# Rescheduling of the side jobs in the softmax attention stage: two fixed job slots per unit on the tensor, scalar and vector engines

A Trainium2 kernel in raw Bass, reviewed for correctness before it was run.

## The reference

~~~python
import numpy as np
import jax
import jax.numpy as jnp
def _softmax(x, axis=-1):
    return jax.nn.softmax(x, axis=axis)
def _gelu(x):
    return jax.nn.gelu(x, approximate=True)
def _silu(x):
    return jax.nn.silu(x)
def _sigmoid(x):
    return jax.nn.sigmoid(x)
def _layernorm(x, axis=-1, eps=1e-05):
    m = jnp.mean(x, axis=axis, keepdims=True)
    v = jnp.var(x, axis=axis, keepdims=True)
    return (x - m) / jnp.sqrt(v + eps)
def _scatter_add(tgt, idx, src, axis=0):
    return tgt.at[idx].add(src)
def _segment_sum(src, seg, n):
    return jax.ops.segment_sum(src, seg, n)
kernel_name = 'mk_hybrid_d1_jaxref_r4_a1b8cd'
def setup_inputs(seed: int=0):
    np.random.seed(seed)
    _w = jnp.asarray
    def _L0_attn_a_setup():
        import jax, jax.numpy as jnp
        import numpy as np
        DIM = 256
        H = 16
        HD = DIM // H
        EPS_DENOM = 1e-06
        EPS_LN = 1e-05
        key = jax.random.key(seed)
        ks = jax.random.split(key, 8)
        B, N = (4, 1024)
        s = 1.0 / np.sqrt(DIM)
        return {'x': jax.random.normal(ks[0], (B, N, DIM), dtype=jnp.float32), 'Wq': jax.random.normal(ks[1], (DIM, DIM), dtype=jnp.float32) * s, 'bq': jnp.zeros((DIM,), dtype=jnp.float32), 'Wk': jax.random.normal(ks[2], (DIM, DIM), dtype=jnp.float32) * s, 'bk': jnp.zeros((DIM,), dtype=jnp.float32), 'Wv': jax.random.normal(ks[3], (DIM, DIM), dtype=jnp.float32) * s, 'bv': jnp.zeros((DIM,), dtype=jnp.float32), 'gamma': jnp.ones((DIM,), dtype=jnp.float32), 'beta': jnp.zeros((DIM,), dtype=jnp.float32)}
    _L0_attn_a_in = _L0_attn_a_setup()
    def _L0_attn_b_setup():
        import math
        import jax, jax.numpy as jnp
        import numpy as np
        NUM_BUCKETS = 32
        MAX_DISTANCE = 128
        HEADS = 8
        DIM_HEAD = 64
        def _relative_position_bucket(rel_pos, num_buckets=NUM_BUCKETS, max_distance=MAX_DISTANCE):
            n = jnp.maximum(-rel_pos, 0)
            max_exact = num_buckets // 2
            is_small = n < max_exact
            val_if_large = max_exact + (jnp.log(jnp.maximum(n, 1).astype(jnp.float32) / max_exact) / math.log(max_distance / max_exact) * (num_buckets - max_exact)).astype(jnp.int32)
            val_if_large = jnp.minimum(val_if_large, num_buckets - 1)
            return jnp.where(is_small, n, val_if_large)
        key = jax.random.key(seed)
        ks = jax.random.split(key, 5)
        b, n, dim = (2, 512, 256)
        inner = HEADS * DIM_HEAD
        return {'x': jax.random.normal(ks[0], (b, n, dim), dtype=jnp.float32), 'Wq': jax.random.normal(ks[1], (dim, inner), dtype=jnp.float32) * dim ** (-0.5), 'Wkv': jax.random.normal(ks[2], (dim, 2 * inner), dtype=jnp.float32) * dim ** (-0.5), 'Wo': jax.random.normal(ks[3], (inner, dim), dtype=jnp.float32) * inner ** (-0.5), 'bo': jnp.zeros((dim,), dtype=jnp.float32), 'rel_emb': jax.random.normal(ks[4], (NUM_BUCKETS, HEADS), dtype=jnp.float32) * 0.02}
    _L0_attn_b_in = _L0_attn_b_setup()
    def _L0_ffn_setup():
        import jax, jax.numpy as jnp
        import numpy as np
        B, S, D = (2, 256, 256)
        E, K, F, FS = (8, 2, 128, 256)
        key = jax.random.key(seed)
        ks = jax.random.split(key, 9)
        s = lambda k, shape, fan: jax.random.normal(k, shape, jnp.float32) * fan ** (-0.5)
        return {'x': jax.random.normal(ks[0], (B, S, D), jnp.float32), 'Wr': s(ks[1], (D, E), D), 'Wg': s(ks[2], (E, D, F), D), 'Wu': s(ks[3], (E, D, F), D), 'Wd': s(ks[4], (E, F, D), F), 'Sg': s(ks[5], (D, FS), D), 'Su': s(ks[6], (D, FS), D), 'Sd': s(ks[7], (FS, D), FS), 'expert_bias': jnp.zeros((E,), jnp.float32)}
    _L0_ffn_in = _L0_ffn_setup()
    _d = {'L0_attn_a_x': _L0_attn_a_in['x'], 'L0_attn_a_Wq': _L0_attn_a_in['Wq'], 'L0_attn_a_bq': _L0_attn_a_in['bq'], 'L0_attn_a_Wk': _L0_attn_a_in['Wk'], 'L0_attn_a_bk': _L0_attn_a_in['bk'], 'L0_attn_a_Wv': _L0_attn_a_in['Wv'], 'L0_attn_a_bv': _L0_attn_a_in['bv'], 'L0_attn_a_gamma': _L0_attn_a_in['gamma'], 'L0_attn_a_beta': _L0_attn_a_in['beta'], 'L0_attn_b_Wq': _L0_attn_b_in['Wq'], 'L0_attn_b_Wkv': _L0_attn_b_in['Wkv'], 'L0_attn_b_Wo': _L0_attn_b_in['Wo'], 'L0_attn_b_bo': _L0_attn_b_in['bo'], 'L0_attn_b_rel_emb': _L0_attn_b_in['rel_emb'], 'L0_ffn_Wr': _L0_ffn_in['Wr'], 'L0_ffn_Wg': _L0_ffn_in['Wg'], 'L0_ffn_Wu': _L0_ffn_in['Wu'], 'L0_ffn_Wd': _L0_ffn_in['Wd'], 'L0_ffn_Sg': _L0_ffn_in['Sg'], 'L0_ffn_Su': _L0_ffn_in['Su'], 'L0_ffn_Sd': _L0_ffn_in['Sd'], 'L0_ffn_expert_bias': _L0_ffn_in['expert_bias']}
    _x0 = _d['L0_attn_a_x']
    _d['L0_attn_a_x'] = jax.random.normal(jax.random.fold_in(jax.random.key(seed), 1), (4, 1024, 256), dtype=_x0.dtype)
    del _x0
    return _d
def reference(L0_attn_a_x, L0_attn_a_Wq, L0_attn_a_bq, L0_attn_a_Wk, L0_attn_a_bk, L0_attn_a_Wv, L0_attn_a_bv, L0_attn_a_gamma, L0_attn_a_beta, L0_attn_b_Wq, L0_attn_b_Wkv, L0_attn_b_Wo, L0_attn_b_bo, L0_attn_b_rel_emb, L0_ffn_Wr, L0_ffn_Wg, L0_ffn_Wu, L0_ffn_Wd, L0_ffn_Sg, L0_ffn_Su, L0_ffn_Sd, L0_ffn_expert_bias):
    def _L0_attn_a_ref(x, Wq, bq, Wk, bk, Wv, bv, gamma, beta):
        import jax, jax.numpy as jnp
        import numpy as np
        DIM = 256
        H = 16
        HD = DIM // H
        EPS_DENOM = 1e-06
        EPS_LN = 1e-05
        B, N, C = x.shape
        q = (x @ Wq.T + bq).reshape(B, N, H, HD)
        k = (x @ Wk.T + bk).reshape(B, N, H, HD)
        v = (x @ Wv.T + bv).reshape(B, N, H, HD)
        q = jax.nn.relu(q)
        k = jax.nn.relu(k)
        kv = jnp.einsum('bnhd,bnhp->bhdp', k, v)
        k_sum = k.sum(axis=1)
        denom = jnp.einsum('bnhd,bhd->bnh', q, k_sum)
        denom = jnp.maximum(denom, EPS_DENOM)[..., None]
        ctx = jnp.einsum('bnhd,bhdp->bnhp', q, kv)
        out = (ctx / denom).reshape(B, N, C)
        y = out + x
        mu = y.mean(axis=-1, keepdims=True)
        var = y.var(axis=-1, keepdims=True)
        return (y - mu) / jnp.sqrt(var + EPS_LN) * gamma + beta
    def _L0_attn_b_ref(x, Wq, Wkv, Wo, bo, rel_emb):
        import math
        import jax, jax.numpy as jnp
        import numpy as np
        NUM_BUCKETS = 32
        MAX_DISTANCE = 128
        HEADS = 8
        DIM_HEAD = 64
        def _relative_position_bucket(rel_pos, num_buckets=NUM_BUCKETS, max_distance=MAX_DISTANCE):
            n = jnp.maximum(-rel_pos, 0)
            max_exact = num_buckets // 2
            is_small = n < max_exact
            val_if_large = max_exact + (jnp.log(jnp.maximum(n, 1).astype(jnp.float32) / max_exact) / math.log(max_distance / max_exact) * (num_buckets - max_exact)).astype(jnp.int32)
            val_if_large = jnp.minimum(val_if_large, num_buckets - 1)
            return jnp.where(is_small, n, val_if_large)
        b, n, dim = x.shape
        h, d = (HEADS, DIM_HEAD)
        scale = d ** (-0.5)
        bias_scale = d ** 0.5
        q = x @ Wq
        kv = x @ Wkv
        k, v = jnp.split(kv, 2, axis=-1)
        def to_heads(t):
            return t.reshape(b, n, h, d).transpose(0, 2, 1, 3)
        q, k, v = (to_heads(q) * scale, to_heads(k), to_heads(v))
        sim = jnp.einsum('bhid,bhjd->bhij', q, k)
        pos = jnp.arange(n)
        rel_pos = pos[None, :] - pos[:, None]
        buckets = _relative_position_bucket(rel_pos)
        bias = rel_emb[buckets]
        bias = bias.transpose(2, 0, 1)[None] * bias_scale
        sim = sim + bias
        causal_mask = jnp.triu(jnp.ones((n, n), dtype=bool), k=1)
        sim = jnp.where(causal_mask, -jnp.finfo(sim.dtype).max, sim)
        attn = jax.nn.softmax(sim, axis=-1)
        out = jnp.einsum('bhij,bhjd->bhid', attn, v)
        out = out.transpose(0, 2, 1, 3).reshape(b, n, h * d)
        return out @ Wo + bo
    def _L0_ffn_ref(x, Wr, Wg, Wu, Wd, Sg, Su, Sd, expert_bias):
        import jax, jax.numpy as jnp
        import numpy as np
        B, S, D = (2, 256, 256)
        E, K, F, FS = (8, 2, 128, 256)
        b, s, d = x.shape
        xf = x.reshape(-1, d)
        T = xf.shape[0]
        logits = xf @ Wr + expert_bias
        top_v, top_i = jax.lax.top_k(logits, K)
        probs = jax.nn.softmax(top_v, axis=-1)
        rw = jnp.zeros_like(logits).at[jnp.arange(T)[:, None], top_i].set(probs)
        gate = jnp.einsum('td,edf->tef', xf, Wg)
        up = jnp.einsum('td,edf->tef', xf, Wu)
        h = jax.nn.silu(gate) * up
        eo = jnp.einsum('tef,efd->ted', h, Wd)
        out = jnp.einsum('te,ted->td', rw, eo)
        out = out + jax.nn.silu(xf @ Sg) * (xf @ Su) @ Sd
        return out.reshape(b, s, d)
    x = L0_attn_a_x
    x = x + _L0_attn_a_ref(_layernorm(x, axis=-1), L0_attn_a_Wq, L0_attn_a_bq, L0_attn_a_Wk, L0_attn_a_bk, L0_attn_a_Wv, L0_attn_a_bv, L0_attn_a_gamma, L0_attn_a_beta)
    x = x + _L0_ffn_ref(_layernorm(x, axis=-1), L0_ffn_Wr, L0_ffn_Wg, L0_ffn_Wu, L0_ffn_Wd, L0_ffn_Sg, L0_ffn_Su, L0_ffn_Sd, L0_ffn_expert_bias)
    x = x + _L0_attn_b_ref(_layernorm(x, axis=-1), L0_attn_b_Wq, L0_attn_b_Wkv, L0_attn_b_Wo, L0_attn_b_bo, L0_attn_b_rel_emb)
    x = x + _L0_ffn_ref(_layernorm(x, axis=-1), L0_ffn_Wr, L0_ffn_Wg, L0_ffn_Wu, L0_ffn_Wd, L0_ffn_Sg, L0_ffn_Su, L0_ffn_Sd, L0_ffn_expert_bias)
    return x
_drawn_inputs = setup_inputs
def setup_inputs(seed=0):
    import zlib
    import numpy as np
    out = dict(_drawn_inputs(seed))
    spreads = {'L0_attn_a_bq': (0.0, 2.0),
     'L0_attn_a_bk': (0.0, 2.0),
     'L0_attn_a_bv': (0.0, 0.1),
     'L0_attn_a_gamma': (1.0, 0.2),
     'L0_attn_a_beta': (0.0, 0.1),
     'L0_attn_b_bo': (0.0, 0.1),
     'L0_ffn_expert_bias': (0.0, 0.1)}
    factors = {'L0_attn_b_rel_emb': 5.368}
    for name, (base, spread) in spreads.items():
        noise = np.random.default_rng([zlib.crc32(name.encode()), seed]).standard_normal(out[name].shape)
        drawn = base * np.exp(spread * noise) if base else spread * noise
        out[name] = jnp.asarray(drawn.astype(out[name].dtype))
    for name, factor in factors.items():
        out[name] = (out[name] * factor).astype(out[name].dtype)
    return out
~~~

## The kernel before

This version passed the check below.

Parts that the change does not touch are left out, as marked.

~~~python
import math
from contextlib import ExitStack
import numpy as np
import concourse.bass as bass
from concourse import mybir
F32 = mybir.dt.float32
F32R = mybir.dt.float32r
U32 = mybir.dt.uint32
ALU = mybir.AluOpType
ACT = mybir.ActivationFunctionType
AX = mybir.AxisListType
P = 128
D = 256
DB = D // P
B, N = 4, 1024
T = B * N // P
CT = 4
CW = CT * P
NCH = T // CT
EPS_LN = 1e-5
E, F, FS = 8, 128, 256
NSH = FS // F
NFB = NSH + E
FBW = 2 * D + D
# ... lines 25 to 31 left out
class Mem:
    def __init__(self, nc, ctx, tag):
        self.nc, self.ctx, self.tag, self.sems = nc, ctx, tag, []
    def sb(self, name, shape, dt=F32):
        return self.ctx.enter_context(self.nc.sbuf_tensor(f"{self.tag}_{name}", shape, dt))
    def ps(self, name, shape, dt=F32):
        return self.ctx.enter_context(self.nc.psum_tensor(f"{self.tag}_{name}", shape, dt))
    def sem(self, name):
        self.sems.append(self.nc.alloc_semaphore(name=f"{self.tag}_{name}"))
# ... lines 41 to 44 left out
def ffn_stage(nc, tag, x_sb, c, dram, out_view=None):
    with ExitStack() as ctx:
        m = Mem(nc, ctx, tag)
        RAW = 4
# ... lines 49 to 111 left out
        with nc.Block() as block:
# ... lines 113 to 322 left out
            def _(dve):
# ... lines 324 to 339 left out
                STEPS = 14
# ... lines 341 to 470 left out
H_A = 16
HD_A = D // H_A
HB_A = P // HD_A
BC = N // CW
BT = N // P
KVW = P + 2 + P
EPS_DEN = 1e-6
def linear_attention_stage(nc, x_sb, c, dram):
    with ExitStack() as ctx:
# ... lines 480 to 538 left out
        with nc.Block() as block:
# ... lines 540 to 548 left out
            def _(pe):
# ... lines 550 to 567 left out
                def keys_values(t, i, fresh):
                    if not fresh:
                        pe.wait_ge(kv_lo_done, (t - 1) * 2)
                    ps = p_ps[i % 2]
                    nc.tensor.matmul(ps[:], pick[:], bkv[:], start=True, stop=False)
                    cols = slice((i % CT) * P, (i % CT + 1) * P)
                    for d in range(DB):
# ... lines 575 to 594 left out
                def body(b, first, last):
                    n, t = b * BC, b * BT
                    transposes(n, 0, first)
                    queries(n, 0)
# ... lines 599 to 615 left out
            def _(act):
# ... lines 617 to 641 left out
                nc.scalar.copy(bkv[0:1, :], bkv_raw[:]).then_inc(w_hi_done, 1)
                norm(0, 0, True)
                def body(b, first, last):
                    n, t = b * BC, b * BT
                    split_xt(n, 0)
                    norm(n + 1, 1, first)
# ... lines 648 to 658 left out
                    nc.scalar.copy(mix_hi[:], mix[:]).then_inc(mix_hi_done, 1)
                    for h in range(BC):
                        act.wait_ge(yrstd_done, n + (h + 1))
                        if not (first and h == 0):
# ... lines 663 to 666 left out
                        if h == 0 and not last:
                            norm(n + BC, 0, False)
                sequences(act, body)
            @block.vector
            def _(dve):
# ... lines 672 to 700 left out
                nc.vector.memset(v2[:, :, :, P:P + 2].bitcast(F32), 1.0).then_inc(set_up, 1)
                ln_stats(0, True)
                dve.wait_ge(zeroed, 3)
                for r in (0, 32):
# ... lines 705 to 711 left out
                def body(b, first, last):
                    n, t = b * BC, b * BT
                    split_xt(n, 0)
                    ln_stats(n + 1, False)
# ... lines 716 to 722 left out
                    if not last:
                        ln_stats(n + BC, False)
                    dve.wait_ge(kvacc_done, t + BT)
                    if not first:
                        dve.wait_ge(mix_lo_done, b)
                    for j in range(DB):
                        dve.wait_ge(part_done, b * DB + (j + 1))
                        nc.vector.tensor_tensor(kv_sum[:, j, :], kv_ps[j][:, 0:P], kv_part[:, j, :], ALU.add).then_inc(mix_step, 1)
                        nc.vector.tensor_scalar(mix[:, j, P:P + HB_A], head_of[:], kv_ps[j][:, P:P + 1], None, ALU.mult).then_inc(mix_step, 1)
                    dve.wait_ge(mix_step, b * 6 + 4)
                    for j in range(DB):
                        nc.vector.tensor_tensor(mix[:, j, 0:P], kv_sum[:, j, :], head_mask[:], ALU.mult).then_inc(mix_step, 1)
                    dve.wait_ge(mix_hi_done, b + 1)
                    nc.vector.tensor_tensor(mix_lo[:], mix[:], mix_hi[:].bitcast(F32), ALU.subtract).then_inc(mix_lo_done, 1)
                    for h in range(BC):
                        for g in range(CT // 2):
                            i = h * CT + g * 2
                            s = (t + i) // 2 if isinstance(t, int) else b * (BT // 2) + i // 2
                            for k in range(2):
                                dve.wait_ge(cx_ready, t + (i + k + 1))
                                nc.vector.tensor_scalar(den[:, k], cx_ps[k][:, :, P:P + HB_A], EPS_DEN, None, ALU.max).then_inc(out_step, 1)
                            dve.wait_ge(out_step, s * 3 + 2)
                            nc.vector.reciprocal(rden[:], den[:]).then_inc(out_step, 1)
# ... lines 746 to 765 left out
            def _(pool):
# ... lines 767 to 779 left out
                def split_q(n, c_):
                    for o in range(DB):
                        pool.wait_ge(q_hi_done, n * DB + (o + 1))
                        nc.gpsimd.tensor_tensor(q_lo[:, c_, o, :], qf[:, o, :], q_hi[:, c_, o, :].bitcast(F32), ALU.subtract).then_inc(q_lo_done, 1)
                ln_rstd(0, True)
                pool.wait_ge(small_in, 16 * 5)
                def body(b, first, last):
                    n = b * BC
                    ln_rstd(n + 1, False)
                    split_q(n, 0)
                    split_q(n + 1, 1)
                    if not last:
                        ln_rstd(n + BC, False)
                    for h in range(BC):
                        rstd_of(n + h, ymv, yveps, yrstd, ymr, ynmr, ymv_done, ypool_step, yrstd_done, yn_done, first and h == 0)
                        u = (n + h) * CT
# ... lines 796 to 807 left out
H_B, HD_B = 8, 64
INNER = H_B * HD_B
NPAIR = H_B // 2
NU = BT // 2
UNITS = H_B * NU
BUCKETS, MAX_DIST = 32, 128
NEAR = 2 * P
SPAN = 3 * P
MASKED = -1e30
SCALE_B = HD_B ** -0.5
LOWEST = -3e38
def softmax_attention_stage(nc, x_sb, c, dram):
    with ExitStack() as ctx:
# ... lines 821 to 823 left out
        WQKV = DB * 3 * INNER
        w_hi = m.sb("w_hi", [P, DB, 3 * INNER], F32R)
        w_lo = m.sb("w_lo", [P, DB, 3 * INNER], F32R)
        wo_hi = m.sb("wo_hi", [P, NPAIR, D], F32R)
        wo_lo = m.sb("wo_lo", [P, NPAIR, D], F32R)
        bo = m.sb("bo", [P, 2 * D], F32R)
        pick = m.sb("pick", [P, P], F32R)
# ... lines 831 to 837 left out
        xn = m.sb("xn", [P, CT, D])
        xt_hi = m.sb("xt_hi", [P, BC, DB, CW], F32R)
        xt_lo = m.sb("xt_lo", [P, BC, DB, CW], F32R)
        q2 = m.sb("q2", [P, 2, 2, N], F32R)
        kn_hi = m.sb("kn_hi", [P, N], F32R)
# ... lines 843 to 862 left out
        band_dram = nc.dram_tensor("band_scratch", (H_B, P, SPAN), F32, kind="Internal").ap()
# ... lines 864 to 867 left out
        w_in, small_in, zeroed, set_up = m.sem("w_in"), m.sem("small_in"), m.sem("zeroed"), m.sem("set_up")
        w_hi_done, w_lo_done = m.sem("w_hi_done"), m.sem("w_lo_done")
        rel_done, band_ready, band_done, band_out, bias_in = (m.sem(s) for s in ("rel_done", "band_ready", "band_done", "band_out", "bias_in"))
        stats_done, mv_done, pool_step, rstd_done, xn_done = (m.sem(s) for s in ("stats_done", "mv_done", "pool_step", "rstd_done", "xn_done"))
        j_ready, job_hi, j_done = m.sem("j_ready"), m.sem("job_hi"), m.sem("j_done")
        k_in = [m.sem(f"k_in{s}") for s in range(2)]
        s_ready, mx_step, nmx_done, exp_done, rsum_done = (m.sem(s) for s in ("s_ready", "mx_step", "nmx_done", "exp_done", "rsum_done"))
        pt_ready, pt_hi_done, pt_lo_done, pv_done = (m.sem(s) for s in ("pt_ready", "pt_hi_done", "pt_lo_done", "pv_done"))
        o_out, o_step, o_done = m.sem("o_out"), m.sem("o_step"), m.sem("o_done")
        TRI = [u * (u + 1) // 2 for u in range(NU + 1)]
        BANKS = H_B * TRI[NU]
        STATS_AT, RSTD_AT, NORM_AT = (UNITS - 11, UNITS - 9), (UNITS - 10, UNITS - 8), (UNITS - 9, UNITS - 8)
        def unit(k):
            return k // NU, k % NU
        def banks_before(b, k):
            return b * BANKS + ((k // NU) * TRI[NU] + TRI[k % NU])
        def bank_of(k, i):
            h, u = unit(k)
            return pt_ps[(h * TRI[NU] + TRI[u] + i) % 2]
        def jobs_at(k, first, last):
            p, r = k // (2 * NU), k % (2 * NU)
            if p % 2 == 0:
                new = [("v", p // 2, i) for i in range(NU)]
            else:
                new = [("x", n, d) for n in range(BC) for d in range(DB)] if p == NPAIR - 1 and not last else []
            y = [("y", p - 1, u) for u in range(NU)] if not (first and p == 0) else [None] * NU
            ahead = not (last and p == NPAIR - 1)
            kq = [(kind, p + 1, i) if ahead else None for kind in "kq" for i in range(BC)]
            out = {0: new[0:2] + [y[1]], 1: new[2:4], 3: [kq[0], y[2]], 4: [kq[1], y[3], kq[2]], 5: [kq[3]], 7: [("y", p, 0)]}.get(r, [])
            return [j for j in out if j]
        def splits(jobs):
            return sum(j[0] != "y" for j in jobs)
        PRO = [("x", n, d) for n in range(BC) for d in range(DB)] + [(kind, NPAIR, n) for kind in "kq" for n in range(BC)]
        JOBS = [sum((jobs_at(k, f, False) for k in range(UNITS)), []) for f in (True, False)]
        def plan(b, first, last):
            at = len(PRO) if first else b * len(JOBS[1]) + (len(PRO) + len(JOBS[0]) - len(JOBS[1]))
            split_at = b * splits(JOBS[1]) + len(PRO)
            steps, n, ns = [], 0, 0
            number = {("y", a - NPAIR, u): at + (JOBS[1].index(("y", a, u)) - len(JOBS[1])) for a in (NPAIR - 2, NPAIR - 1) for u in range(NU)
                      if not first and ("y", a, u) in JOBS[1]}
            for k in range(UNITS):
                steps.append([])
                for j in jobs_at(k, first, last):
                    number[j] = at + n
                    steps[-1].append((j, at + n, split_at + ns))
                    n, ns = n + 1, ns + (j[0] != "y")
            return steps, number
        LAST, LAST_NUMBER = plan(B - 1, False, True)
        TAIL_AT = (B - 1) * len(JOBS[1]) + (len(PRO) + len(JOBS[0]) - len(JOBS[1])) + sum(len(s) for s in LAST)
        TAIL = [(("y", NPAIR - 1, u), TAIL_AT + u - 1) for u in range(1, NU)]
        def sequences(eng, body):
            body(0, True, False)
            with loop(nc, eng, 1, B - 1) as b:
                body(b, False, False)
            body(B - 1, False, True)
        def after(b, k):
            return (b, k + 1) if k < UNITS - 1 else (b + 1, 0)
        def before(b, k):
            return (b, k - 1) if k else (b - 1, UNITS - 1)
        with nc.Block() as block:
            @block.sync
            def _(sp):
                sp.dma_start(w_raw[:, :WQKV], dram["w_qkv_b"]).then_inc(w_in, 16)
                sp.dma_start(w_raw[:, WQKV:], dram["w_o_b"]).then_inc(w_in, 16)
                for tile, name in ((bo_raw, "b_o_b"), (rel[:], "rel_emb"), (by_dist[:], "by_dist")):
                    sp.dma_start(tile, dram[name]).then_inc(small_in, 16)
                for h in range(H_B):
                    sp.wait_ge(band_done, h + 1)
                    sp.dma_start(band_dram[h], band[h]).then_inc(band_out, 16)
                sp.wait_ge(band_out, 16 * H_B)
                for h in range(H_B):
                    skewed = bass.AP(tensor=band_dram.tensor, offset=h * P * SPAN + P - 1, ap=[[SPAN - 1, P], [1, NEAR]])
                    sp.dma_start(bias[:, h, :], skewed).then_inc(bias_in, 16)
                def spread(g, number, fresh):
                    sp.wait_ge(j_done, number + 1)
                    for s in range(2):
                        if not fresh:
                            sp.wait_ge(s_ready, g * (4 * NU) + 2 * NU * (s - 1))
                        rows = slice(s * HD_B, (s + 1) * HD_B)
                        for dst, src in ((k_hi2, kn_hi), (k_lo2, kn_lo)):
                            for half in range(2):
                                sp.dma_start(dst[half * HD_B:(half + 1) * HD_B, s, :].bitcast(F32), src[rows, :].bitcast(F32)).then_inc(k_in[s], 16)
                spread(0, PRO.index(("k", NPAIR, BC - 1)), True)
                def body(b, first, last):
                    _, number = plan(b, first, last)
                    for p in range(1, NPAIR + (not last)):
                        spread(b * NPAIR + p, number["k", p, BC - 1], False)
                sequences(sp, body)
            @block.tensor
            def _(pe):
                three = lambda x, y: ((x[0], y[0]), (x[0], y[1]), (x[1], y[0]))
                xt, w = (xt_hi, xt_lo), (w_hi, w_lo)
                def scores(b, k, t, q_number, fresh):
                    K = b * UNITS + k
                    h, u = unit(k)
                    s = h % 2
                    if u == 0 and t == 0:
                        if s == 0:
                            pe.wait_ge(j_done, q_number + 1)
                        pe.wait_ge(k_in[s], (b * NPAIR + h // 2) * 64 + 64)
                    if not fresh:
                        pe.wait_ge(exp_done, K * 2 + (t - 1))
# ... lines 970 to 976 left out
                def turn(b, k, i, fresh):
                    u = unit(k)[1]
                    nb = banks_before(b, k) + i
                    if i == 0:
                        pe.wait_ge(exp_done, (b * UNITS + k) * 2 + 2)
                    if not fresh:
                        pe.wait_ge(pt_lo_done, nb - 1)
                    bank = bank_of(k, i)
                    for a in range(2):
                        kt = 2 * i + a
                        for t in range(2):
                            src = zeros[:] if kt > 2 * u + t else prob[:, k % 2, t, kt * P:(kt + 1) * P]
                            last = nc.tensor.transpose(bank[:, a, t * P:(t + 1) * P], src, c.ident[:])
                    last.then_inc(pt_ready, 1)
                def product(b, k, i, v_number, fresh):
                    u = unit(k)[1]
                    pe.wait_ge(pt_lo_done, banks_before(b, k) + (i + 1))
                    if i == 0 and not fresh:
                        pe.wait_ge(o_out, (b * UNITS + k) * 3)
                    if v_number is not None:
                        pe.wait_ge(j_done, v_number + 1)
                    for a in range(2):
# ... lines 999 to 1002 left out
                    if i == u:
                        pe.wait_ge(rsum_done, b * UNITS + k + 1)
                        for t in range(2):
                            last = nc.tensor.transpose(o_ps[:, (2 + t) * P:(3 + t) * P], rsum[:, k % 2, t:t + 1].to_broadcast([P, P]), c.ident[:])
                        last.then_inc(pv_done, 1)
                def job(b, j, number):
                    kind, a, i = j
                    if not (isinstance(number, int) and number == 0):
                        pe.wait_ge(j_done, number)
                    if kind == "x":
                        pe.wait_ge(xn_done, (b + 1) * (BC * CT) + (a + 1) * CT)
                        for t in range(CT):
                            last = nc.tensor.transpose(j_ps[:, t * P:(t + 1) * P], xn[:, t, i * P:(i + 1) * P], c.ident[:])
                    if kind in "kq":
                        lo = (INNER if kind == "k" else 0) + (a % NPAIR) * P
                        terms = [(ww[:, d, lo:lo + P], xx[:, i, d, :]) for d in range(DB) for ww, xx in three(w, xt)]
                        for n, (ww, xx) in enumerate(terms):
                            last = nc.tensor.matmul(j_ps[:], ww, xx, start=(n == 0), stop=(n == len(terms) - 1))
                    if kind == "v":
                        lo = 2 * INNER + a * D
                        for t in range(2):
# ... lines 1024 to 1026 left out
                            for n, (xx, ww) in enumerate(terms):
                                last = nc.tensor.matmul(j_ps[:, t * D:(t + 1) * D], xx, ww, start=(n == 0), stop=(n == len(terms) - 1))
                    if kind == "y":
                        pe.wait_ge(o_done, (b * NPAIR + a) * NU + (i + 1))
                        pair = a % NPAIR
                        if pair == 0:
                            nc.tensor.matmul(j_ps[:], pick[:], bo[:], start=True, stop=False)
                        for t in range(2):
                            cols = slice((2 * i + t) * P, (2 * i + t + 1) * P)
                            for n, (oo, ww) in enumerate(three((o_hi, o_lo), (wo_hi, wo_lo))):
                                last = nc.tensor.matmul(j_ps[:, t * D:(t + 1) * D], oo[:, cols], ww[:, pair, :],
                                                        start=(n == 0 and pair > 0), stop=(n == 2 and (pair > 0 or t == 1)))
                    last.then_inc(j_ready, 1)
                pe.wait_ge(rel_done, 1)
                pe.wait_ge(small_in, 48)
                for h in range(H_B):
                    if h >= 4:
                        pe.wait_ge(band_done, h - 3)
                    lo = (h // 2 % 2) * CW
                    nc.tensor.matmul(s_ps[h % 2][:, lo:lo + SPAN], rel_wide[:, h, :], by_dist[:], start=True, stop=True).then_inc(band_ready, 1)
                pe.wait_ge(w_lo_done, 3)
                pe.wait_ge(set_up, 2)
                for i, j in enumerate(PRO):
                    job(-1, j, i)
                pe.wait_ge(band_done, H_B)
                for t in range(2):
                    scores(0, 0, t, len(PRO) - 1, True)
                def body(b, first, last):
                    steps, number = plan(b, first, last)
                    for k in range(UNITS):
                        jobs = list(steps[k])
                        if not (last and k == UNITS - 1):
                            for t in range(2):
                                scores(*after(b, k), t, number.get(("q", (k + 1) // (2 * NU), BC - 1)), False)
                        u = unit(k)[1]
                        pb, pk = before(b, k)
                        ph, pu = unit(pk) if not (first and k == 0) else (0, -1)
                        for i in range(max(u, pu) + 1):
                            if i <= pu:
                                product(pb, pk, i, number["v", ph // 4, i] if ph % 4 == 0 and i == pu else None, first and k == 1)
                            if i <= u:
                                turn(b, k, i, first and banks_before(0, k) + i < 2)
                            if jobs:
                                job(b, *jobs.pop(0)[:2])
                        for j in jobs:
                            job(b, *j[:2])
                sequences(pe, body)
                for i in range(NU):
                    product(B - 1, UNITS - 1, i, None, False)
                for j, number in TAIL:
                    job(B - 1, j, number)
            @block.scalar
            def _(act):
                def norm(n):
                    act.wait_ge(rstd_done, n + 1)
                    for j in range(CT):
                        nc.scalar.activation(xn[:, j:j + 1, :], x_sb[:, dyn(n * CT + j), :], ACT.Identity,
                                             bias=nmr[:, j:j + 1], scale=rstd[:, j:j + 1]).then_inc(xn_done, 1)
                def job(b, j, number, fresh=False):
                    kind, a, i = j
                    if kind == "y":
                        return
                    act.wait_ge(j_ready, number + 1)
                    cols = slice(i * CW, (i + 1) * CW)
                    if kind == "x":
                        last = nc.scalar.copy(xt_hi[:, a, i, :], j_ps[:])
                    if kind == "k":
                        if not fresh:
                            for s in range(2):
                                act.wait_ge(k_in[s], (b * NPAIR + a) * 64)
                        last = nc.scalar.copy(kn_hi[:, cols], j_ps[:])
                    if kind == "q":
# ... lines 1099 to 1103 left out
                    last.then_inc(job_hi, 1)
                def exps(b, k, t, fresh):
                    keys = (2 * unit(k)[1] + t + 1) * P
                    act.wait_ge(nmx_done, (b * UNITS + k) * 2 + (t + 1))
                    if not fresh:
                        act.wait_ge(pt_ready, banks_before(*before(b, k)))
# ... lines 1110 to 1114 left out
                def out(b, k, fresh):
                    K = b * UNITS + k
                    u = unit(k)[1]
                    s = unit(k)[0] % 2
                    rows = slice(s * HD_B, (s + 1) * HD_B)
                    act.wait_ge(pv_done, K + 1)
                    if s == 0 and not fresh:
                        act.wait_ge(o_done, b * (NPAIR * NU) + (unit(k)[0] // 2 - 1) * NU + (u + 1))
                    nc.scalar.copy(oa[rows, u, :], o_ps[0:HD_B, 0:2 * P]).then_inc(o_out, 1)
                    nc.scalar.copy(ob[rows, u, :], o_ps[HD_B:P, 0:2 * P]).then_inc(o_out, 1)
                    nc.scalar.copy(rb[rows, u, :], o_ps[rows, 2 * P:]).then_inc(o_out, 1)
                act.wait_ge(w_in, 32)
                nc.scalar.copy(w_hi[:].rearrange("p d n -> p (d n)"), w_raw[:, :WQKV]).then_inc(w_hi_done, 1)
                nc.scalar.copy(wo_hi[:].rearrange("p g n -> p (g n)"), w_raw[:, WQKV:]).then_inc(w_hi_done, 1)
                act.wait_ge(zeroed, 2)
                act.wait_ge(small_in, 48)
                nc.scalar.copy(bo[0:1, :], bo_raw).then_inc(w_hi_done, 1)
                norm(0)
                for i, j in enumerate(PRO):
                    job(-1, j, i, True)
                    if i == DB - 1:
                        norm(1)
                act.wait_ge(w_lo_done, 3)
                for t in range(2):
                    exps(0, 0, t, True)
                def body(b, first, last):
                    steps, _ = plan(b, first, last)
                    for k in range(UNITS):
                        jobs = list(steps[k])
                        more = not (last and k == UNITS - 1)
                        u = unit(k)[1]
                        pu = unit(before(b, k)[1])[1] if not (first and k == 0) else -1
                        if more:
                            exps(*after(b, k), 0, first and k == 0)
                        for i in range(max(u, pu) + 1):
                            if i <= u:
                                split_pt(b, k, i)
                            if jobs:
                                job(b, *jobs.pop(0)[:2])
                            if i == 0 and more:
                                exps(*after(b, k), 1, first and k == 0)
                            if i == pu:
                                out(*before(b, k), first and k <= 2 * NU)
                        for j in jobs:
                            job(b, *j[:2])
                        if not last and k in NORM_AT:
                            norm((b + 1) * BC + NORM_AT.index(k))
                sequences(act, body)
                out(B - 1, UNITS - 1, False)
            @block.vector
            def _(dve):
                def ln_stats(n, fresh):
                    if not fresh:
                        dve.wait_ge(rstd_done, n)
                    for j in range(CT):
                        nc.vector.bn_stats(stats[:, j, :], x_sb[:, dyn(n * CT + j), :]).then_inc(stats_done, 1)
                    wait_apart(nc, dve, c, stats_done, n * CT + CT)
                    for j in range(CT):
                        nc.vector.bn_aggr(mv[:, j, :], stats[:, j, :]).then_inc(mv_done, 1)
                def job(b, j, number, split_number):
                    kind, a, i = j
                    if kind == "y":
                        dve.wait_ge(j_ready, number + 1)
                    else:
                        dve.wait_ge(job_hi, split_number + 1)
                    cols = slice(i * CW, (i + 1) * CW)
                    if kind == "x":
                        last = nc.vector.tensor_tensor(xt_lo[:, a, i, :], j_ps[:], xt_hi[:, a, i, :].bitcast(F32), ALU.subtract)
                    if kind == "k":
# ... lines 1184 to 1191 left out
                    if kind == "y":
                        xs = x_sb[:, dyn((b if a >= 0 else b - 1) * BT + 2 * i, 2), :]
                        last = nc.vector.tensor_tensor(xs, j_ps[:].rearrange("p (t d) -> p t d", t=2), xs, ALU.add)
                    last.then_inc(j_done, 1)
                def maxima(b, k, t):
                    K = b * UNITS + k
# ... lines 1198 to 1203 left out
                    if far:
                        nc.vector.tensor_reduce(mx[:, t, 1:2], s_ps[t][:, 0:far], AX.X, ALU.max).then_inc(mx_step, 1)
                    else:
                        nc.vector.memset(mx[:, t, 1:2], LOWEST).then_inc(mx_step, 1)
                    nc.vector.tensor_tensor_reduce(out=s_ps[t][:, near], in0=s_ps[t][:, near], in1=bias[:, h, NEAR - (tile + 1) * P + far:], op0=ALU.add,
# ... lines 1209 to 1211 left out
                def reciprocals(b, k, fresh):
                    if not fresh:
                        dve.wait_ge(pv_done, b * UNITS + k - 1)
                    dve.wait_ge(exp_done, (b * UNITS + k) * 2 + 2)
                    nc.vector.reciprocal(rsum[:, k % 2, :], psum_of[:, k % 2, :]).then_inc(rsum_done, 1)
                def split_pt(b, k, i):
# ... lines 1218 to 1222 left out
                nc.vector.memset(zeros[:], 0.0).then_inc(set_up, 1)
                ln_stats(0, True)
                dve.wait_ge(zeroed, 2)
                for r in (0, 32):
                    last = nc.vector.memset(pick[r:r + 1, :].bitcast(F32), 1.0)
                last.then_inc(set_up, 1)
                dve.wait_ge(small_in, 48)
                nc.vector.tensor_copy(rel_wide, rel[:].unsqueeze(2).to_broadcast([BUCKETS + 1, H_B, P])).then_inc(rel_done, 1)
                for h in range(H_B):
                    lo = (h // 2 % 2) * CW
                    dve.wait_ge(band_ready, h + 1)
                    nc.vector.tensor_copy(band[h], s_ps[h % 2][:, lo:lo + SPAN]).then_inc(band_done, 1)
                for i, (hi, lo, raw) in enumerate(((w_hi, w_lo, w_raw[:, :WQKV]), (wo_hi, wo_lo, w_raw[:, WQKV:]))):
                    flat = lambda x: x[:].rearrange("p d n -> p (d n)")
                    dve.wait_ge(w_hi_done, i + 1)
                    nc.vector.tensor_tensor(flat(lo), raw, flat(hi).bitcast(F32), ALU.subtract).then_inc(w_lo_done, 1)
                dve.wait_ge(w_hi_done, 3)
                nc.vector.tensor_tensor(bo[32:33, :], bo_raw, bo[0:1, :].bitcast(F32), ALU.subtract).then_inc(w_lo_done, 1)
                ln_stats(1, False)
                for i, j in enumerate(PRO):
                    job(-1, j, i, i)
                dve.wait_ge(bias_in, 16 * H_B)
                for t in range(2):
                    maxima(0, 0, t)
                def body(b, first, last):
                    steps, _ = plan(b, first, last)
                    for k in range(UNITS):
                        jobs = list(steps[k])
                        reciprocals(b, k, first and k < 2)
                        if not (last and k == UNITS - 1):
                            for t in range(2):
                                maxima(*after(b, k), t)
                        for i in range(unit(k)[1] + 1):
                            split_pt(b, k, i)
                            if jobs:
                                job(b, *jobs.pop(0))
                        for j in jobs:
                            job(b, *j)
                        if not last and k in STATS_AT:
                            ln_stats((b + 1) * BC + STATS_AT.index(k), False)
                sequences(dve, body)
                for j, number in TAIL:
                    job(B - 1, j, number, None)
            @block.gpsimd
            def _(pool):
                def ln_rstd(n, fresh):
                    if not fresh:
                        pool.wait_ge(xn_done, n * CT)
                    pool.wait_ge(mv_done, n * CT + CT)
                    nc.gpsimd.tensor_tensor(veps[:], mv[:, :, 1], c.eps[:], ALU.add).then_inc(pool_step, 1)
                    pool.wait_ge(pool_step, n * 3 + 1)
                    nc.gpsimd.tensor_tensor(rstd[:], veps[:], c.minus_half[:], ALU.pow).then_inc(pool_step, 1)
                    pool.wait_ge(pool_step, n * 3 + 2)
                    nc.gpsimd.tensor_tensor(mr[:], mv[:, :, 0], rstd[:], ALU.mult).then_inc(pool_step, 1)
                    pool.wait_ge(pool_step, n * 3 + 3)
                    nc.gpsimd.tensor_tensor(nmr[:], mr[:], c.minus_one[:], ALU.mult).then_inc(rstd_done, 1)
                def combine(b, k, y_number):
                    u = unit(k)[1]
                    G = b * (NPAIR * NU) + (k // (2 * NU) * NU + u)
                    cols = slice(u * 2 * P, (u + 1) * 2 * P)
                    pool.wait_ge(o_out, (b * UNITS + k) * 3 + 3)
                    if not (isinstance(G, int) and G == 0):
                        pool.wait_ge(o_done, G)
# ... lines 1286 to 1288 left out
                    pool.wait_ge(o_step, G * 3 + 2)
                    if y_number is not None:
                        pool.wait_ge(j_ready, y_number + 1)
                    nc.gpsimd.tensor_tensor(carrier[:], c.eps[:, 0:1], c.eps[:, 0:1], ALU.add)
                    nc.gpsimd.tensor_scalar(o_hi[:, cols], oa[:, u, :], 1.0, 1.0, ALU.mult, ALU.mult).then_inc(o_step, 1)
                    pool.wait_ge(o_step, G * 3 + 3)
                    nc.gpsimd.tensor_tensor(o_lo[:, cols], oa[:, u, :], o_hi[:, cols].bitcast(F32), ALU.subtract).then_inc(o_done, 1)
                ln_rstd(0, True)
                ln_rstd(1, False)
                def body(b, first, last):
                    _, number = plan(b, first, last)
                    for k in range(UNITS):
                        pb, pk = before(*before(b, k))
                        if unit(pk)[0] % 2 and not (first and k < 2):
                            p, u = pk // (2 * NU) if k >= 2 else -1, unit(pk)[1]
                            combine(pb, pk, None if first and p == 0 else number["y", p - 1, u])
                        if not last and k in RSTD_AT:
                            ln_rstd((b + 1) * BC + RSTD_AT.index(k), False)
                sequences(pool, body)
                for k in (UNITS - 2, UNITS - 1):
                    combine(B - 1, k, LAST_NUMBER["y", NPAIR - 2, unit(k)[1]])
        m.clear_sems()
class Consts:
# ... lines 1312 to 1345 left out
def by_dist():
# ... lines 1347 to 1352 left out
    for col in range(SPAN):
        if n[col] >= 0:
            table[bucket[col], col] += 1 / SCALE_B ** 2
            table[BUCKETS - 1, col] -= 1 / SCALE_B ** 2
        else:
            table[BUCKETS, col] = MASKED
    return table
def layouts(v):
    a = {k: np.asarray(x) for k, x in v.items()}
    gate, up, downw = a["L0_ffn_Wg"], a["L0_ffn_Wu"], a["L0_ffn_Wd"]
    w_ffn = np.empty((NFB, P, FBW), np.float32)
    for fb in range(NFB):
        if fb < NSH:
            cols = slice(fb * F, (fb + 1) * F)
            g, u, d = a["L0_ffn_Sg"][:, cols], a["L0_ffn_Su"][:, cols], a["L0_ffn_Sd"][cols]
        else:
            g, u, d = gate[fb - NSH], up[fb - NSH], downw[fb - NSH]
        for k in range(DB):
# ... lines 1371 to 1373 left out
    out = {
# ... lines 1375 to 1382 left out
        "w_qkv_b": np.concatenate([a["L0_attn_b_Wq"], a["L0_attn_b_Wkv"]], axis=1).reshape(DB, P, 3 * INNER).transpose(1, 0, 2).reshape(P, -1),
        "w_o_b": a["L0_attn_b_Wo"].reshape(NPAIR, P, D).transpose(1, 0, 2).reshape(P, -1),
        "b_o_b": np.tile(a["L0_attn_b_bo"].reshape(1, D), (1, 2)),
        "rel_emb": np.concatenate([a["L0_attn_b_rel_emb"], np.ones((1, H_B), np.float32)]),
# ... lines 1387 to 1391 left out
        "iota8": np.tile(np.arange(E, dtype=np.float32), (P, 1)),
    }
    return {k: np.ascontiguousarray(x) for k, x in out.items()}
def kernel(**inputs):
    import concourse.bacc as bacc
# ... lines 1397 to 1399 left out
    dram = {k[3:]: nc.dram_tensor(k, x.shape, mybir.dt.from_np(x.dtype), kind="ExternalInput").ap() for k, x in arrays.items()}
    dram["out"] = nc.dram_tensor("out", (B * N, D), F32, kind="ExternalOutput").ap()
    build(nc, dram)
    r = run_bass_kernel_spmd(nc, [arrays], core_ids=[0])
    return r.results[0]["out"].reshape(B, N, D)
~~~

## The change

The side jobs of the softmax attention stage (value, key and query projections, transposes of the next sequence's normalised input, output projections) share the one PSUM tile `j_ps` and run between the attention units. The change gives every unit two fixed slots, an early one right after the next unit's scores and a late one after the unit's products and transposes, in place of a list popped inside the inner loop. `jobs_at` now returns a pair with `None` for an empty slot, spreads the jobs more evenly over the eight units of a head pair, and lets both exponentials of the next unit run before the probability splits. The numbering in `plan`, `JOBS` and `TAIL_AT` skips empty slots.

~~~diff
--- before.py
+++ after.py
@@ -888,18 +888,20 @@
             p, r = k // (2 * NU), k % (2 * NU)
             if p % 2 == 0:
                 new = [("v", p // 2, i) for i in range(NU)]
             else:
-                new = [("x", n, d) for n in range(BC) for d in range(DB)] if p == NPAIR - 1 and not last else []
+                new = [("x", n, d) for n in range(BC) for d in range(DB)] if p == NPAIR - 1 and not last else [None] * 4
             y = [("y", p - 1, u) for u in range(NU)] if not (first and p == 0) else [None] * NU
             ahead = not (last and p == NPAIR - 1)
             kq = [(kind, p + 1, i) if ahead else None for kind in "kq" for i in range(BC)]
-            out = {0: new[0:2] + [y[1]], 1: new[2:4], 3: [kq[0], y[2]], 4: [kq[1], y[3], kq[2]], 5: [kq[3]], 7: [("y", p, 0)]}.get(r, [])
-            return [j for j in out if j]
+            return {0: (y[1], new[0]), 1: (new[1], new[2]), 2: (new[3], None), 3: (y[2], kq[0]), 4: (kq[1], kq[2]), 5: (kq[3], None),
+                    7: (y[3], ("y", p, 0))}.get(r, (None, None))
+        def jobs_of(k, first, last):
+            return [j for j in jobs_at(k, first, last) if j]
         def splits(jobs):
             return sum(j[0] != "y" for j in jobs)
         PRO = [("x", n, d) for n in range(BC) for d in range(DB)] + [(kind, NPAIR, n) for kind in "kq" for n in range(BC)]
-        JOBS = [sum((jobs_at(k, f, False) for k in range(UNITS)), []) for f in (True, False)]
+        JOBS = [sum((jobs_of(k, f, False) for k in range(UNITS)), []) for f in (True, False)]
         def plan(b, first, last):
             at = len(PRO) if first else b * len(JOBS[1]) + (len(PRO) + len(JOBS[0]) - len(JOBS[1]))
             split_at = b * splits(JOBS[1]) + len(PRO)
             steps, n, ns = [], 0, 0
@@ -907,14 +909,15 @@
                       if not first and ("y", a, u) in JOBS[1]}
             for k in range(UNITS):
                 steps.append([])
                 for j in jobs_at(k, first, last):
-                    number[j] = at + n
-                    steps[-1].append((j, at + n, split_at + ns))
-                    n, ns = n + 1, ns + (j[0] != "y")
+                    steps[-1].append(j and (j, at + n, split_at + ns))
+                    if j:
+                        number[j] = at + n
+                        n, ns = n + 1, ns + (j[0] != "y")
             return steps, number
         LAST, LAST_NUMBER = plan(B - 1, False, True)
-        TAIL_AT = (B - 1) * len(JOBS[1]) + (len(PRO) + len(JOBS[0]) - len(JOBS[1])) + sum(len(s) for s in LAST)
+        TAIL_AT = (B - 1) * len(JOBS[1]) + (len(PRO) + len(JOBS[0]) - len(JOBS[1])) + sum(len(jobs_of(k, False, True)) for k in range(UNITS))
         TAIL = [(("y", NPAIR - 1, u), TAIL_AT + u - 1) for u in range(1, NU)]
         def sequences(eng, body):
             body(0, True, False)
             with loop(nc, eng, 1, B - 1) as b:
@@ -1053,24 +1056,24 @@
                     scores(0, 0, t, len(PRO) - 1, True)
                 def body(b, first, last):
                     steps, number = plan(b, first, last)
                     for k in range(UNITS):
-                        jobs = list(steps[k])
+                        early, late = steps[k]
                         if not (last and k == UNITS - 1):
                             for t in range(2):
                                 scores(*after(b, k), t, number.get(("q", (k + 1) // (2 * NU), BC - 1)), False)
+                        if early:
+                            job(b, *early[:2])
                         u = unit(k)[1]
                         pb, pk = before(b, k)
                         ph, pu = unit(pk) if not (first and k == 0) else (0, -1)
                         for i in range(max(u, pu) + 1):
                             if i <= pu:
                                 product(pb, pk, i, number["v", ph // 4, i] if ph % 4 == 0 and i == pu else None, first and k == 1)
                             if i <= u:
                                 turn(b, k, i, first and banks_before(0, k) + i < 2)
-                            if jobs:
-                                job(b, *jobs.pop(0)[:2])
-                        for j in jobs:
-                            job(b, *j[:2])
+                        if late:
+                            job(b, *late[:2])
                 sequences(pe, body)
                 for i in range(NU):
                     product(B - 1, UNITS - 1, i, None, False)
                 for j, number in TAIL:
@@ -1139,25 +1142,25 @@
                     exps(0, 0, t, True)
                 def body(b, first, last):
                     steps, _ = plan(b, first, last)
                     for k in range(UNITS):
-                        jobs = list(steps[k])
+                        early, late = steps[k]
                         more = not (last and k == UNITS - 1)
                         u = unit(k)[1]
                         pu = unit(before(b, k)[1])[1] if not (first and k == 0) else -1
                         if more:
                             exps(*after(b, k), 0, first and k == 0)
+                        if early:
+                            job(b, *early[:2])
+                        if more:
+                            exps(*after(b, k), 1, first and k == 0)
                         for i in range(max(u, pu) + 1):
                             if i <= u:
                                 split_pt(b, k, i)
-                            if jobs:
-                                job(b, *jobs.pop(0)[:2])
-                            if i == 0 and more:
-                                exps(*after(b, k), 1, first and k == 0)
                             if i == pu:
                                 out(*before(b, k), first and k <= 2 * NU)
-                        for j in jobs:
-                            job(b, *j[:2])
+                        if late:
+                            job(b, *late[:2])
                         if not last and k in NORM_AT:
                             norm((b + 1) * BC + NORM_AT.index(k))
                 sequences(act, body)
                 out(B - 1, UNITS - 1, False)
@@ -1246,19 +1249,19 @@
                     maxima(0, 0, t)
                 def body(b, first, last):
                     steps, _ = plan(b, first, last)
                     for k in range(UNITS):
-                        jobs = list(steps[k])
+                        early, late = steps[k]
                         reciprocals(b, k, first and k < 2)
                         if not (last and k == UNITS - 1):
                             for t in range(2):
                                 maxima(*after(b, k), t)
+                        if early:
+                            job(b, *early)
                         for i in range(unit(k)[1] + 1):
                             split_pt(b, k, i)
-                            if jobs:
-                                job(b, *jobs.pop(0))
-                        for j in jobs:
-                            job(b, *j)
+                        if late:
+                            job(b, *late)
                         if not last and k in STATS_AT:
                             ln_stats((b + 1) * BC + STATS_AT.index(k), False)
                 sequences(dve, body)
                 for j, number in TAIL:
~~~

## The check

The check is the build for the chip, then a run in the instruction-level simulator with its race detector on. The run must end, and the outputs must be finite and agree with the reference within bounds. The ways it can end:

A. it passes
B. a data race: two accesses to the same memory (SBUF, PSUM or DRAM) that nothing orders, a PSUM bank conflict among them
C. a semaphore race: a wait that different increments can meet, or an increment or clear that is not ordered with a wait and can change what the wait sees
D. deadlock or hang: instructions wait on each other for ever, whether the build finds the cycle, the simulator stops, or the run times out
E. NaN or inf turns up in an output or on the way
F. wrong values: finite, but they differ from the reference by more than the check allows
G. a read of memory that was never written or still holds another tile's data, or an access out of bounds
H. the build refuses the kernel: no space, an operand or instruction that the hardware rules do not allow, or a check of the builder such as low-precision accumulation
I. the chip stops the program with an error

## The review, before the run

The constants are NU = 4, UNITS = 32, BC = 2, CT = 4, with p = k // 8 and r = k % 8.

**`xn`, least trust.** The tile is `[P, CT, D]`, one buffer for one 512-row chunk. ACT writes it in `norm`; PE reads it in the "x" jobs. x(n,0) reads columns 0:128 of each row tile and x(n,1) reads columns 128:256.

`norm` waits only on `act.wait_ge(rstd_done, n + 1)`. Nothing in it waits for PE to finish with the old chunk. That protection comes only from ACT's program order: an ACT "x" job waits `act.wait_ge(j_ready, number + 1)`, so any later `norm` follows that job's transposes. The prologue relies on the same thing with `if i == DB - 1: norm(1)`.

`NORM_AT` is `(UNITS - 9, UNITS - 8)` = (23, 24), and the change leaves it alone.
- Before: k = 24 (p = 3, r = 0) held `new[0:2]`, so ACT passed x(0,0) and x(0,1) before the second `norm` at the end of step 24.
- After: k = 24 holds `(y[1], new[0])`, so only x(0,0). x(0,1) moves to k = 25 early and x(1,0) to k = 25 late.

Trace b = 0:
- `norm(2)` at the end of step 23 brings `xn_done` to 12.
- In step 24 ACT does x(0,0), then `norm(3)` overwrites all of `xn`.
- PE reaches x(0,1) in step 25. Its wait is `xn_done >= 8 + 4 = 12`, already met by `norm(2)`.
- Its other waits do not help. `j_done` needs only x(0,0). `scores` for unit 26 needs only unit 25's exponentials, which ACT issues in step 24 before `norm(3)`.

The reverse order is missing too. `ln_rstd(3)` waits for `xn_done >= 12` and the statistics, not for `j_ready` of x(0,1). So PE's read of `xn[:, t, 128:256]` and ACT's write of the same bytes are unordered. If ACT wins, the second half of `xt` for that chunk holds the next chunk's rows and k, q and v are wrong. The detector should report the race first. It recurs in every non-last sequence.

**Job numbering.** PE, ACT and DVE all walk early then late for each k, and `None` consumes no number. `JOBS` and `TAIL_AT` use `jobs_of`, so the counts agree. `number["y", -2, u]` counts from the end of `JOBS[1]`, a suffix that `JOBS[0]` shares. Safe.

**`o_hi`/`o_lo`.** `y[3]` moves from r = 4 to r = 7. `combine` for (p, 3) runs at pool step 8p + 9 and waits for `j_ready` of y(p−1, 3), issued by PE at 8p + 7. y(p, 0) at r = 7 late needs the combine of pool step 8p + 6. No cycle.

**v.** v(·,0..3) land at r = 0 late, 1 early, 1 late and 2 early. Products needing them run at steps 1 to 4 with `v_number` waits, each after its job in PE order. The previous heads' last products finish within r = 0, before the new v0. Safe.

**`kn_hi`, `k_hi2`, q.** Keys finish at r = 4 early, queries at r = 5 early. `scores` for the next pair, at r = 7, waits for `j_done` and `k_in`. `spread` still waits on `s_ready`. Safe.

**`xt`.** x jobs end at k = 26 early, before kq at k = 27 late. v(1,·) of the old sequence ended in p = 2. Safe apart from what x(0,1) reads.

**Exponentials moved earlier.** `exps(k+1, 1)` needs maxima that DVE issues before its early job, and scores that PE issues at the start of step k. Its `prob` slot is guarded by the `pt_ready` wait covering the turns of unit k−1. No circular wait.

**`j_ps`.** Each PE job waits for `j_done >= number`, so the bank has one user at a time.

Shapes, dtypes, space and numerics do not change.

Chances: A 4%, B 89%, C 1%, D 2%, E 0%, F 3%, G 1%, H 0%, I 0%.

Forecast: B.

## The result

The version failed with a data race.

~~~text
RaceCondition: Single-core race (core 0)
READ(b_xn) without proper synchronization with prior op WRITE(b_xn) which is Activation instruction #663, but this READ is only synchronized with Activation instructions through #662.
Prior Instruction I-11302 : ACT Activation wait:S[b_rstd_done]>=4 out=[dt.float32@b_xn_set:[[1024, 128], [1, 256]]] in=[dt.float32@all_x_set+3072:[[8192, 128], [1, 256]], dt.float32@b_nmr_set:[[4, 128], [1, 1]], dt.float32@b_rstd_set:[[4, 128], [1, 1]], 0] func=ActivationFunctionType.Identity  update:S[b_xn_done]++1
Current Instruction I-6606 :  PE Matmult wait:S[b_xn_done]>=12 out=[dt.float32@b_j_set:[[512, 128], [1, 128]]] in=[dt.float32@all_ident_set:[[128, 128], [1, 128]], dt.float32@b_xn_set+128:[[1024, 128], [1, 128]]] start_tensor_calc=True stop_tensor_calc=True is_transpose=True tile_size=(128, 128) tile_position=(0, 0) 
~~~

## The repair

A later version passed the same check. Against the failing version:

~~~diff
--- before.py
+++ after.py
@@ -870,36 +870,36 @@
         rel_done, band_ready, band_done, band_out, bias_in = (m.sem(s) for s in ("rel_done", "band_ready", "band_done", "band_out", "bias_in"))
         stats_done, mv_done, pool_step, rstd_done, xn_done = (m.sem(s) for s in ("stats_done", "mv_done", "pool_step", "rstd_done", "xn_done"))
         j_ready, job_hi, j_done = m.sem("j_ready"), m.sem("job_hi"), m.sem("j_done")
         k_in = [m.sem(f"k_in{s}") for s in range(2)]
         s_ready, mx_step, nmx_done, exp_done, rsum_done = (m.sem(s) for s in ("s_ready", "mx_step", "nmx_done", "exp_done", "rsum_done"))
         pt_ready, pt_hi_done, pt_lo_done, pv_done = (m.sem(s) for s in ("pt_ready", "pt_hi_done", "pt_lo_done", "pv_done"))
         o_out, o_step, o_done = m.sem("o_out"), m.sem("o_step"), m.sem("o_done")
         TRI = [u * (u + 1) // 2 for u in range(NU + 1)]
         BANKS = H_B * TRI[NU]
-        STATS_AT, RSTD_AT, NORM_AT = (UNITS - 11, UNITS - 9), (UNITS - 10, UNITS - 8), (UNITS - 9, UNITS - 8)
+        STATS_AT, RSTD_AT, NORM_AT = (UNITS - 11, UNITS - 9), (UNITS - 10, UNITS - 8), (UNITS - 9, UNITS - 7)
         def unit(k):
             return k // NU, k % NU
         def banks_before(b, k):
             return b * BANKS + ((k // NU) * TRI[NU] + TRI[k % NU])
         def bank_of(k, i):
             h, u = unit(k)
             return pt_ps[(h * TRI[NU] + TRI[u] + i) % 2]
         def jobs_at(k, first, last):
             p, r = k // (2 * NU), k % (2 * NU)
             if p % 2 == 0:
                 new = [("v", p // 2, i) for i in range(NU)]
             else:
                 new = [("x", n, d) for n in range(BC) for d in range(DB)] if p == NPAIR - 1 and not last else [None] * 4
             y = [("y", p - 1, u) for u in range(NU)] if not (first and p == 0) else [None] * NU
             ahead = not (last and p == NPAIR - 1)
             kq = [(kind, p + 1, i) if ahead else None for kind in "kq" for i in range(BC)]
-            return {0: (y[1], new[0]), 1: (new[1], new[2]), 2: (new[3], None), 3: (y[2], kq[0]), 4: (kq[1], kq[2]), 5: (kq[3], None),
+            return {0: (y[1], new[0]), 1: (new[1], y[2]), 2: (new[2], None), 3: (new[3], kq[0]), 4: (kq[1], kq[2]), 5: (kq[3], None),
                     7: (y[3], ("y", p, 0))}.get(r, (None, None))
         def jobs_of(k, first, last):
             return [j for j in jobs_at(k, first, last) if j]
         def splits(jobs):
             return sum(j[0] != "y" for j in jobs)
         PRO = [("x", n, d) for n in range(BC) for d in range(DB)] + [(kind, NPAIR, n) for kind in "kq" for n in range(BC)]
         JOBS = [sum((jobs_of(k, f, False) for k in range(UNITS)), []) for f in (True, False)]
         def plan(b, first, last):
             at = len(PRO) if first else b * len(JOBS[1]) + (len(PRO) + len(JOBS[0]) - len(JOBS[1]))
~~~

## Which parts matter

Each of these was run through the same check:

- only the part of the repair at lines 879 to 879 (from `STATS_AT, RSTD_AT, NORM_AT = (UNITS - 11, UNITS - 9), (UNITS - 10, UNI`) of the failing version: deadlocked ("DeadlockException: Deadlock detected! / simulate(): machine quiescent with 35 timeline(s) still parked — deadlock: /   core 0 I-11319: parked on SemWait { wait: SyncWait { sync_type: semaphore, id: 118, ant_name: Some("b_j_ready"), wait_mode: sem_ge_imm, wait_value: Some(41), wait_reg: None }, receive_overhead_ns: 8 }")
- only the part of the repair at lines 896 to 896 (from `return {0: (y[1], new[0]), 1: (new[1], new[2]), 2: (new[3], None), 3: `) of the failing version: failed with a data race, as before

## Why

**The fault.** `xn` holds one chunk of 512 rows: `m.sb("xn", [P, CT, D])`. ACT fills it in `norm(n)`, whose only wait is `act.wait_ge(rstd_done, n + 1)`. No wait there asks whether PE has finished transposing the previous chunk. ACT's program order gives the only protection: ACT's job for an "x" item waits `act.wait_ge(j_ready, number + 1)`, so a `norm` placed after that job follows the transposes. For this to hold, both "x" jobs that read the chunk of `norm(n)` must stand before `norm(n + 1)` on ACT.

`NORM_AT` is (23, 24). Before the change, step 24 carried `new[0:2]`, so both x(0,0) and x(0,1) preceded the second `norm`. After it, `0: (y[1], new[0]), 1: (new[1], new[2])` leaves x(0,0) in step 24 and puts x(0,1) in step 25. `norm` still sits at the end of step 24.

**The message.** The write reads `all_x_set+3072`, which is row tile 3072 / 256 = 12, and waits for `b_rstd_done` >= 4. That is `norm(3)` with j = 0. The read starts at `b_xn_set+128`, the second column half of row tile 0, and waits for `b_xn_done` >= 12. That is x(0,1) with b = 0: 1·8 + 1·4 = 12, which `norm(2)` already satisfies.

Counted out, 8 + 9 + 8 + 12 = 37 jobs precede step 24, so y(2,1), x(0,0), x(0,1) and x(1,0) are 37, 38, 39 and 40. PE's x(0,1) waits for `j_done` >= 39. That covers x(0,0) and, through DVE's `job_hi` wait, ACT's copy for it. This copy is the last ACT work before `norm(3)`, which fits "only synchronized with Activation instructions through #662" with the write at #663.

**The repair needs both lines.**
- Job table alone: x(0,1) is still in step 25 and `norm(3)` still at the end of step 24. The run failed with the race as before.
- `NORM_AT` = (23, 25) alone: in step 25 ACT comes first to late job x(1,0), number 40, and only after it to `norm(3)`. ACT parks on `j_ready` >= 41, the value in the deadlock message. PE, in its job x(1,0), must first see `xn_done` >= 8 + 8 = 16, and only `norm(3)` can raise it from 12. Each waits for the other.
- Together: `norm(3)` follows ACT's early job x(0,1) in step 25, and x(1,0) moves to step 26, after `norm(3)`. This passed.

This is a cure. PE's last transpose of x(0,1) raises `j_ready`, ACT waits for it, and only then overwrites `xn`. The guard remains implicit in the placement.

In the job table, the essential move is x(1,0) out of step 25, with x(1,1) kept after it. `y[2]` into the freed slot is rearrangement. A table with x(1,0) in step 26 early, x(1,1) in step 26 late and `y[2]` left in step 27 should serve as well (not run). `jobs_of`, the `None` handling in `plan`, `TAIL_AT` and the earlier exponentials are unchanged by the repair and have no part in the fault.

**Not settled.** The runs do not show the values that the failing version would have produced, or a report from the looped trips, where the same order recurs by the code.

## On a chip

Yes, it can do harm: by the code, if ACT's `norm(3)` overtakes PE's transposes of x(0,1), part of the `d` = 1 half of that chunk's `xt` takes the next chunk's rows, and the keys, queries and values built from it are wrong without any error being raised. The Trainium skill's "Trainium Architecture — The Big Picture" says that engines run independently, are ordered only by semaphores, and that unsynchronised access to the same memory is a real hazard; how often the chip would lose this race is not shown.

## The review in hindsight

The review named the fault before the run, in its first item. The deciding step was to ask what stops `norm` from overwriting `xn`, find that its wait says nothing of PE, and conclude that "That protection comes only from ACT's program order". It then placed the unchanged `NORM_AT` beside the new job table: "After: k = 24 holds `(y[1], new[0])`, so only x(0,0)."

It also closed the other ways in which an order might exist: `xn_done` >= 12 already met by `norm(2)`, `j_done` covering only x(0,0), the waits of `scores` for unit 26, and the waits of `ln_rstd(3)`. The message confirms the pair of accesses and the wait value. The items called safe are consistent with the repaired version passing, since it keeps the slot scheme and the way of numbering, though it moves some of the value and output jobs to other slots. No real flaw shows.

## What to carry to other kernels

When a schedule table moves jobs between steps, look for other tables that name step numbers, such as `NORM_AT` here, and check each pair of writer and reader that only their order kept safe. For a buffer with one slot, ask which wait holds the refill until the last read: a refill that waits only for its own inputs may be protected by placement alone, or not at all. Moving the refill later needs the second check as well: no job that needs the new data may stand before the refill on the engine that does the refilling, or the race becomes a deadlock, as the partial repair showed.
